# A change to a kernel

A Trainium2 kernel in raw Bass. Each change is traced through the code before it is run; then its result is given, and at the end why.

## The inputs

From the reference program:

~~~python
kernel_name = 'mk_seq_postln_d1_jaxref_r2_ef2616'
_drawn_inputs = setup_inputs
def setup_inputs(seed: int=0):
    np.random.seed(seed)
    _w = jnp.asarray
    def _L0_attn_setup():
        import jax, jax.numpy as jnp
        import numpy as np
        B, N, D = (4, 2048, 512)
        H, M = (16, 128)
        DH = D // H
        def _feature_map(t, omega):
            t_omega = jnp.einsum('bhnd,dm->bhnm', t, omega)
            norm_sq = 0.5 * jnp.sum(t * t, axis=-1, keepdims=True)
            return jnp.exp(t_omega - norm_sq)
        key = jax.random.key(seed)
        ks = jax.random.split(key, 6)
        x = jax.random.normal(ks[0], (B, N, D), dtype=jnp.float32)
        Wqkv = jax.random.normal(ks[1], (D, 3 * D), dtype=jnp.float32) * 0.02
        bqkv = jnp.zeros((3 * D,), dtype=jnp.float32)
        Wout = jax.random.normal(ks[2], (D, D), dtype=jnp.float32) * 0.02
        bout = jnp.zeros((D,), dtype=jnp.float32)
        omega = jax.random.normal(ks[3], (DH, M), dtype=jnp.float32)
        return {'x': x, 'Wqkv': Wqkv, 'bqkv': bqkv, 'Wout': Wout, 'bout': bout, 'omega': omega}
    _L0_attn_in = _L0_attn_setup()
    def _L0_ffn_setup():
        import jax, jax.numpy as jnp
        import numpy as np
        R = 64
        key = jax.random.key(seed)
        k1, k2, k3 = jax.random.split(key, 3)
        B, S, D_IN, D_OUT = (8, 2048, 512, 512)
        x = jax.random.normal(k1, (B, S, D_IN), dtype=jnp.float32)
        weight = jax.random.normal(k2, (D_OUT, D_IN), dtype=jnp.float32) * (1.0 / np.sqrt(D_IN))
        disha = jax.random.normal(k3, (R, D_OUT), dtype=jnp.float32) * 0.01
        return {'x': x, 'weight': weight, 'disha': disha}
    _L0_ffn_in = _L0_ffn_setup()
    _d = {'L0_attn_x': _L0_attn_in['x'], 'L0_attn_Wqkv': _L0_attn_in['Wqkv'], 'L0_attn_bqkv': _L0_attn_in['bqkv'], 'L0_attn_Wout': _L0_attn_in['Wout'], 'L0_attn_bout': _L0_attn_in['bout'], 'L0_attn_omega': _L0_attn_in['omega'], 'L0_ffn_weight': _L0_ffn_in['weight'], 'L0_ffn_disha': _L0_ffn_in['disha']}
    _x0 = _d['L0_attn_x']
    _d['L0_attn_x'] = jax.random.normal(jax.random.fold_in(jax.random.key(seed), 1), (8, 2048, 512), dtype=_x0.dtype)
    del _x0
    return _d
def setup_inputs(seed=0):
    import zlib
    import numpy as np
    out = dict(_drawn_inputs(seed))
    spreads = {'L0_attn_bqkv': (0.0, 0.1), 'L0_attn_bout': (0.0, 0.1)}
    factors = {}
    for name, (base, spread) in spreads.items():
        noise = np.random.default_rng([zlib.crc32(name.encode()), seed]).standard_normal(out[name].shape)
        drawn = base * np.exp(spread * noise) if base else spread * noise
        out[name] = jnp.asarray(drawn.astype(out[name].dtype))
    for name, factor in factors.items():
        out[name] = (out[name] * factor).astype(out[name].dtype)
    return out
~~~

## The kernel

This version passes the check below. Parts that the changes do not touch are left out, as marked.

~~~python
from contextlib import ExitStack
import concourse.bass as bass
from concourse import mybir
F32 = mybir.dt.float32
F16 = mybir.dt.float16
BF16 = mybir.dt.bfloat16
ALU = mybir.AluOpType
ACT = mybir.ActivationFunctionType
B, N, D = 8, 2048, 512
H, M = 16, 128
DH = D // H
P = 128
CHUNK = 512
CPB = N // CHUNK
TPC = CHUNK // P
KB = D // P
G = D // P
HPG = H // G
HALF = CHUNK // 2
W1 = DH + 1
WS = 16.0
NORM_MIN = -60000.0
STACK = 98
NORM_STEP = P // H
MOVES = 16 * (3 * HPG + 2)
LN_EPS = 1e-5
DEN_EPS = 1e-6
ORDER = """
KP0. KF7' KP0 QN' KF8' KV6' Z0' FF1'. KV7' FF1' AT2' KF9' KV8' KP1. NM6' KP1 KF10' NM7' WO2'. KV9'
WO2' AT3' QF0 KF11' KP2. Y2' KV10' Z1' KP2 QP0. KF12' KV11' QF1 QP0 WO3'. KV12' QF2 KF13' WO3' YT2'
KP3. KF14' QF3 KP3 KV13' QF4 KF15' QP1. KV14' Y3' QF5 KN QF6 QP1 FF2'. QF7 KV15' FF2' KFIN' VP0.
YT3' Z2' VP0 NM0 FF3'. FF3' NM1 VP1. AT0 NM2 VP1 QF8 Z3' KF0 NM3 QP2. QP2 KF1 WO0. KV0 QF9 WO0 KF2
VP2. AT1 KV1 QF10 Y0 VP2 KF3 QF11 WO1. QF12 YT0 KV2 QF13 WO1 QF14 QP3. KF4 QF15 XS QP3 KV3 Y1 VP3.
VP3 KV4 FF0. KF5 NM4 FF0 YT1 KV5 KF6 NM5
"""
ORDER_FIRST = """
KP0. KF4' KP0 KV3' KF5' KP1. KFIN' KV4' KF6' KP1 KV5' KF7' KP2. KV6' KF8' KP2 KV7' KF9' KP3. KV8' KF10'
# ... lines 38 to 40 left out
ORDER_K = """
KP0. KF4' KP0 KV3' KF5' KP1. KV4' KF6' KP1 KV5' KF7' KP2. KV6' KF8' KV7' KF9' KP2 KV8' KF10' KP3. KV9' KF11'
KV10' KF12' KP3 KV11' KF13' KV12' KF14' VP0. KV13' KF15' KV14' KN VP0 KV15' VP1. VP1 VP2. VP2 XS KF0
VP3. KF1 KV0 VP3 KF2 KV1 KF3 KV2
"""
ORDER_LAST = """
QN' FF1'. AT2' KF7' NM6' FF1' KV6' KF8' KV7' KF9' Z0' WO2'. KV8' NM7' KF10' KV9' WO2' AT3' KF11' Z1'
QP0. KV10' KF12' QP0 KV11' KV12' Y2' QF0 KF13' KF14' WO3'. YT2' KV13' WO3' QP1. KF15' KV14' QF1 QP1
QF2 Y3' FF2'. YT3' KV15' QF3 KFIN' FF2' QF4 QP2. QF5 QP2 QF6 QF7 Z2' QP3. NM0 QP3 NM1 FF3'. AT0 FF3'
NM2 QF8 NM3 WO0. Z3' QF9 WO0 AT1 QF10 QF11 WO1. Y0 QF12 WO1 QF13 YT0 QF14 QF15 FF0. Y1 FF0 NM4 YT1
NM5
"""
def pieces(text):
    out = []
    for word in text.split():
        kind = word.rstrip(".'0123456789")
        index = int(word[len(kind):].rstrip(".'") or 0)
        halved = kind in ("KP", "VP", "QP", "WO", "FF")
        out.append((kind, index, "first" if word.endswith(".") else "last" if halved else "all",
                    int("'" in word)))
    return out
def later(order, kinds):
    keyed = [(n + kinds.get(p[0], 0) + (0.5 if p[0] in kinds else 0), p) for n, p in enumerate(order)]
    return [p for _, p in sorted(keyed, key=lambda x: x[0])]
PE_ORDERS = [pieces(text) for text in (ORDER_FIRST, ORDER, ORDER_LAST, ORDER_K)]
ENDED = [[p for p in order if p[2] != "first"] for order in PE_ORDERS]
DVE_LAGS = {"AT": 1, "FF": 1, "KF": 1, "KP": 1, "QF": 1, "QN": 2, "QP": 1, "VP": 1, "WO": 2, "YT": 2, "Z": 1}
DVE_ORDERS = [later(order, DVE_LAGS) for order in ENDED]
SP_ORDERS = 4 * [pieces("""
XT NRQ' ST0' ST1' STK LX1 LX0 NRK ST2' ST3' LX3 LX2 STQ
""")]
A_KINDS = ("KP", "VP", "KN", "KF", "KV", "KFIN", "XS", "XT", "STK", "NRK")
Q_KINDS = ("QP", "QN", "STQ", "NRQ")
def build(nc, xt, x, wqkv, bqk, bv, wout, bout, omega, wffn, disha, out):
    ctx = ExitStack()
    with ctx:
        def sb(name, shape, dt):
            return ctx.enter_context(nc.sbuf_tensor(name, shape, dt))
        def ps(name):
            return ctx.enter_context(nc.psum_tensor(name, [P, 512], F32))
        def sem(name):
            return ctx.enter_context(nc.semaphore(name))
        wqkv_hi, wqkv_lo = (sb(f"wqkv_{s}", [P, KB, 3 * D], F16) for s in ("hi", "lo"))
        wout_hi, wout_lo = (sb(f"wout_{s}", [P, KB, D], F16) for s in ("hi", "lo"))
        wffn_hi, wffn_lo = (sb(f"wffn_{s}", [P, KB, D], F16) for s in ("hi", "lo"))
        xt_f = sb("xt_f", [P, KB, CHUNK], F32)
        xt_hi, xt_lo = (sb(f"xt_{s}", [P, CPB, KB, CHUNK], F16) for s in ("hi", "lo"))
# ... lines 88 to 91 left out
        squares = {s: sb(f"squares_{s}", [P, G, CHUNK], F32) for s in "kq"}
# ... lines 93 to 101 left out
        attn = sb("attn", [P, D], F32)
        at_hi, at_lo = (sb(f"at_{s}", [P, KB, P], F16) for s in ("hi", "lo"))
        yt_hi, yt_lo = (sb(f"yt_{s}", [P, 2, KB, P], F16) for s in ("hi", "lo"))
        rows = sb("rows", [P, TPC, D], F32)
        stats = sb("stats", [P, 2, 6], F32)
        mean_var = sb("mean_var", [P, 2, 2, 2], F32)
        rstd = sb("rstd", [P, 2, 2], F32)
        minus_half = sb("minus_half", [P, 1], F32)
        bias_qk = sb("bias_qk", [P, 2 * G], F32)
        bias_qk16 = sb("bias_qk16", [P, 2 * G], F32)
# ... lines 112 to 114 left out
        omega_s = sb("omega_s", [P, M], F16)
        norm_w = sb("norm_w", [P, 32], F32)
        ident = sb("ident", [P, P], F32)
        w_stage = q_feat[:, :, :].rearrange("p h n -> p (h n)").rearrange("p (s n) -> p s n", s=2)
        w_place = [w_stage[:, 0, 0:3 * D], w_stage[:, 1, 0:3 * D]] + \
            [squares[s][:, :, :].rearrange("p g n -> p (g n)")[:, 0:3 * D] for s in "kq"] + \
            [w_stage[:, 0, :], w_stage[:, 1, :]]
        kv_f = squares["k"][:, :, :].rearrange("p g n -> p (g n)")[:, 0:H * W1].rearrange(
# ... lines 123 to 125 left out
        kv_ps = [ps("kv_ps0"), ps("kv_ps1")]
        bank_a, bank_kf = ps("bank_a"), ps("bank_kf")
        bank_qf, bank_nm = ps("bank_qf"), ps("bank_nm")
        bank_x, bank_y = ps("bank_x"), ps("bank_y")
        def bank_of(b, c, kind, i):
            if kind in ("KP", "VP", "KN"):
                if isinstance(b, int) and b == 0:
                    return bank_x if kind == "KN" and shared(b, c) else bank_a if kind == "KN" else bank_y if i % 2 else bank_a
                return bank_a
            return bank_y if kind in ("WO", "FF") else bank_x
        def heads(bank):
            return bank[:, 0:8 * W1].rearrange("p (h w) -> p h w", w=W1)
        SETUP_JOBS = KB + 2
        names = """const_loaded w_hi w_ready pool_const dve_const setup kp_done vp_done kn_done kf_done kv_done
            k_hi k_sq k_lo v_hi_done v_lo_done kn_hi kn_lo k_exp kfl kfin fin_a fin_b fin_c k_stacked
            qp_done qn_done qf_done nm_done at_done wo_done yt_done ff_done q_hi q_sq q_lo qn_hi qn_lo
            q_exp qfl q_stacked den_done rec_done normed at_hi_done at_lo_done yt_hi_done yt_lo_done
            xb_done r1_done st1 ag1 var1 rstd1 y_done r2_done st2 ag2 var2 rstd2 z_done
            xt_loaded xt_hi_done xt_lo_done dve_waited sp_waited""".split()
        S = {n: sem(n) for n in names}
        w_loaded = [sem(f"w_loaded{n}") for n in range(SETUP_JOBS)]
        x_loaded = [sem(f"x_loaded{t}") for t in range(TPC)]
        stored = [sem(f"stored{t}") for t in range(TPC)]
        def wait(eng, name, value):
            if not isinstance(value, int) or value > 0:
                eng.wait_ge(S[name] if isinstance(name, str) else name, value)
        def chunk_of(b, c, kind, back=0):
            first = 0 if kind in A_KINDS else CPB - 1 if kind in Q_KINDS else CPB
            return CPB * b + c - back - first
        def runs(b, c, kind, back=0):
            return not isinstance(b, int) or 0 <= chunk_of(b, c, kind, back) < B * CPB
        def order_at(b, c):
            if not isinstance(b, int):
                return 1
            return 3 if b < 0 or b == 0 and c < CPB - 1 else 0 if b == 0 else 2 if b >= B else 1
        def shared(b, c):
            return order_at(b, c) == 3
        def slots(eng, orders, step):
            def slot(b, c):
                for kind, i, what, back in orders[order_at(b, c)]:
                    if runs(b, c, kind, back) and (kind != "KFIN" or (c - back) % CPB == CPB - 1):
                        step(b, c - back, kind, i, what)
            def iteration(b):
                for c in range(CPB):
                    slot(b, c)
            for b in range(B + 1):
                iteration(b)
            slot(B, CPB)
        block = ctx.enter_context(nc.Block())
        @block.sync
        def _(sp):
            def load_xt(k):
                sp.dma_start(xt_f[:, :, :], xt[k, :, :, :]).then_inc(S["xt_loaded"], 16)
# ... lines 179 to 193 left out
            def carry():
                sp.sem_inc(S["sp_waited"], 1)
            def load_x(b, c, t, n):
                tile = TPC * n + t
                wait(sp, stored[t], 16 * n)
                carry()
                sp.dma_start(rows[:, t, :], x[tile if isinstance(b, int) else sp.snap(tile), :, :]
                             ).then_inc(x_loaded[t], 16)
            def store(b, c, t, n):
                tile = TPC * n + t
                wait(sp, "z_done", tile + 1)
                carry()
                sp.dma_start(out[tile if isinstance(b, int) else sp.snap(tile), :, :], rows[:, t, :]
                             ).then_inc(stored[t], 16)
            def stack_up(s, n, name):
                def rows_of(row, t):
                    for j in range(HPG):
                        sp.dma_start(stack[s][DH * row:DH * (row + 1), :, j, :],
                                     t[DH * j:DH * (j + 1), :, :]).then_inc(S[name], 16)
# ... lines 213 to 219 left out
            def stack_norms(s, n, name):
                wait(sp, f"{s}n_lo", n + 1)
                for r in range(2):
                    sp.dma_start(stack[s][96 + r:97 + r, :, :, :].rearrange("p g j n -> p (g j) n"),
                                 half_norm[0:P:NORM_STEP, r, :]).then_inc(S[name], 16)
            def step(b, c, kind, i, what):
                kA, j, jq = 4 * b + c, 4 * b - 4 + c, 4 * b - 3 + c
                if kind == "XT":
                    n = (kA + 1) % (B * CPB)
                    n = n if isinstance(b, int) else sp.snap(n)
                    wait(sp, "xt_lo_done", kA + 1)
                    carry()
                    load_xt(n)
                elif kind == "STK":
                    stack_up("k", kA, "k_stacked")
                elif kind == "NRK":
                    stack_norms("k", kA, "k_stacked")
                elif kind == "STQ":
                    stack_up("q", jq, "q_stacked")
                elif kind == "NRQ":
                    stack_norms("q", jq, "q_stacked")
                elif kind == "LX":
                    load_x(b, c, i, j)
                elif kind == "ST":
                    store(b, c, i, j)
            slots(sp, SP_ORDERS, step)
            for t in range(TPC):
                sp.wait_ge(stored[t], 16 * B * CPB)
            sp.wait_ge(S["xt_loaded"], 16 * (B * CPB + 1))
        @block.tensor
        def _(pe):
            pe.wait_ge(S["setup"], 1)
            pe.wait_ge(S["pool_const"], 2)
            FREED = {"KP": ("k_lo", 4), "VP": ("v_lo_done", 4), "KN": ("kn_lo", 1), "QP": ("q_lo", 4),
                     "QN": ("qn_lo", 1), "AT": ("at_lo_done", 4), "YT": ("yt_lo_done", 4),
                     "WO": ("r1_done", 4), "FF": ("r2_done", 4)}
            def bank_free(b, c, kind, i):
                bank = bank_of(b, c, kind, i)
                order = ENDED[order_at(b, c)]
                at = next(n for n, p in enumerate(order) if p[:2] == (kind, i))
                there, order = c + order[at][3], order[:at]
                while not isinstance(b, int) and there > -CPB or isinstance(b, int) and CPB * b + there >= 0:
                    for k, n, _, back in reversed(order):
                        where = b + there // CPB if isinstance(b, int) else b
                        if k in FREED and bank_of(where, there % CPB, k, n) is bank and runs(b, there, k, back):
                            name, per = FREED[k]
                            wait(pe, name, per * chunk_of(b, there, k, back) + n + 1)
                            return
                    there -= 1
                    order = ENDED[order_at(b + there // CPB if isinstance(b, int) else b, there % CPB)]
            def twelve(bank, parts, what, done):
                at = [(kb, s, m) for kb in range(KB) for s, m in (("hi", "hi"), ("lo", "hi"), ("hi", "lo"))]
                for n in (range(0, 6) if what == "first" else range(6, 12)):
                    lhs, rhs = parts(*at[n])
                    last = nc.tensor.matmul(bank[:, :], lhs, rhs, start=n == 0, stop=n == 11)
                if what == "last":
                    last.then_inc(S[done], 1)
            w3, xt_p = {"hi": wqkv_hi, "lo": wqkv_lo}, {"hi": xt_hi, "lo": xt_lo}
            at_p, wo_p = {"hi": at_hi, "lo": at_lo}, {"hi": wout_hi, "lo": wout_lo}
            yt_p, wf_p = [{"hi": yt_hi[:, u, :, :], "lo": yt_lo[:, u, :, :]} for u in range(2)], {"hi": wffn_hi, "lo": wffn_lo}
            def norms(bank, done):
                for g in range(G):
                    last = nc.tensor.matmul(bank[32 * g:32 * (g + 1), :],
                                            norm_w[:, :], squares[done[0]][:, g, :], start=True, stop=True,
                                            skip_group_check=True)
                last.then_inc(S[done], 1)
            def step(b, c, kind, i, what):
# ... lines 287 to 303 left out
                elif kind == "KF":
                    t, g = i // G, i % G
                    if i == 0:
                        wait(pe, "k_stacked", MOVES * (kA + 1))
                    wait(pe, "k_exp", 16 * kA + i)
                    for jj in range(HPG):
                        last = nc.tensor.matmul(bank_kf[:, M * jj:M * (jj + 1)],
                                                stack["k"][0:STACK, g, jj, P * t:P * (t + 1)],
                                                omega_s[0:STACK, :], start=True, stop=True)
                    last.then_inc(S["kf_done"], 1)
                elif kind == "KV":
                    t, g = i // G, i % G
                    if g == 0:
                        wait(pe, "v_lo_done", TPC * kA + t + 1)
                    if i == 0 and c == 0:
                        wait(pe, "kfin", b)
                    wait(pe, "kfl", 16 * kA + i + 1)
                    for jj in range(HPG):
                        h = HPG * g + jj
# ... lines 323 to 342 left out
                elif kind == "QN":
                    wait(pe, "q_sq", G * (jq + 1))
                    bank_free(b, c, kind, i)
                    norms(bank_of(b, c, kind, i), "qn_done")
                elif kind == "QF":
                    half, pair = i // 8, i % 8
                    if i == 0:
                        wait(pe, "q_stacked", MOVES * (j + 1))
                    wait(pe, "q_exp", 16 * j + i)
                    for e in range(2):
                        hh = 2 * pair + e
                        last = nc.tensor.matmul(bank_qf[:, HALF * e:HALF * (e + 1)], omega_s[0:STACK, :],
                                                stack["q"][0:STACK, hh % G, hh // G,
                                                           HALF * half:HALF * (half + 1)],
                                                start=True, stop=True)
                    last.then_inc(S["qf_done"], 1)
                elif kind == "NM":
                    t, u = i // 2, i % 2
                    wait(pe, "qfl", 16 * j + 8 * (t // 2 + 1))
                    if i == 0:
                        wait(pe, "kfin", b)
                    wait(pe, "normed", 8 * j + i)
                    for hl in range(8):
                        h = 8 * u + hl
                        hh = G * (h % HPG) + h // HPG
                        pos = slice(P * (t % 2), P * (t % 2 + 1))
                        o = bank_nm[:, W1 * hl:W1 * (hl + 1)]
                        nc.tensor.matmul(o, q_feat_hi[:, hh, pos], kv_hi[:, h, :], start=True, stop=False)
                        nc.tensor.matmul(o, q_feat_hi[:, hh, pos], kv_lo[:, h, :], start=False, stop=False)
                        last = nc.tensor.matmul(o, q_feat_lo[:, hh, pos], kv_hi[:, h, :], start=False,
                                                stop=True)
                    last.then_inc(S["nm_done"], 1)
                elif kind in ("AT", "YT"):
                    if kind == "AT":
                        wait(pe, "normed", 8 * j + 2 * i + 2)
                    else:
                        wait(pe, "y_done", TPC * j + i + 1)
                    bank_free(b, c, kind, i)
                    src = attn[:, :] if kind == "AT" else rows[:, i, :]
                    for kb in range(KB):
                        last = nc.tensor.transpose(bank_x[:, P * kb:P * (kb + 1)],
                                                   src[:, P * kb:P * (kb + 1)], ident[:, :])
                    last.then_inc(S["at_done" if kind == "AT" else "yt_done"], 1)
                elif kind in ("WO", "FF"):
                    if what == "first":
                        wait(pe, "at_lo_done" if kind == "WO" else "yt_lo_done", TPC * j + i + 1)
                        bank_free(b, c, kind, i)
                    l, r = (at_p, wo_p) if kind == "WO" else (yt_p[i % 2], wf_p)
# ... lines 391 to 394 left out
        def _(act):
# ... lines 396 to 403 left out
            def square(s, bank, i, first_bias):
                m = first_bias + i
                nc.scalar.activation(squares[s][:, i, :], bank[:, :], ACT.Square,
                                     bias=bias_qk[:, m:m + 1], scale=1.0 / WS).then_inc(S[f"{s}_sq"], 1)
            def step(b, c, kind, i, what):
                kA, j, jq = 4 * b + c, 4 * b - 4 + c, 4 * b - 3 + c
                if kind == "KP":
                    project("k", bank_of(b, c, kind, i), kA, i, G)
                    if i == 0:
                        wait(act, "kn_done", kA)
                        if c == 1:
                            wait(act, "kfin", b)
                    square("k", bank_of(b, c, kind, i), i, G)
                elif kind == "QP":
                    project("q", bank_x, jq, i, 0)
                    if i == 0:
                        wait(act, "qn_done", jq)
                    square("q", bank_x, i, 0)
                elif kind == "VP":
                    wait(act, "vp_done", TPC * kA + i + 1)
                    if i == 0:
                        wait(act, "kv_done", 16 * kA)
                    nc.scalar.activation(v_hi[:, i, :, 0:DH],
                                         bank_of(b, c, kind, i)[:, :].rearrange("p (h d) -> p h d", d=DH),
                                         ACT.Copy).then_inc(S["v_hi_done"], 1)
                elif kind == "KF":
                    wait(act, "kf_done", 16 * kA + i + 1)
                    wait(act, "kv_done", 16 * kA + i - 1)
                    nc.scalar.activation(k_feat[:, i % 2, :], bank_kf[:, :], ACT.Exp,
                                         scale=1.0 / WS).then_inc(S["k_exp"], 1)
                elif kind == "QF":
                    wait(act, "qf_done", 16 * j + i + 1)
                    if isinstance(b, int) and j == 0 and i == 0:
                        wait(act, "w_ready", SETUP_JOBS)
                    if i % 8 == 0:
                        wait(act, "nm_done", 8 * j + i // 2)
                    pair = i % 8
                    nc.scalar.activation(q_feat[:, 2 * pair:2 * pair + 2, :],
                                         bank_qf[:, :].rearrange("p (e n) -> p e n", e=2), ACT.Exp,
                                         scale=1.0 / WS).then_inc(S["q_exp"], 1)
                elif kind == "AT":
                    wait(act, "at_done", TPC * j + i + 1)
                    wait(act, "wo_done", TPC * j + i)
                    nc.scalar.activation(at_hi[:, :, :], bank_x[:, :].rearrange("p (k n) -> p k n", k=KB),
                                         ACT.Copy).then_inc(S["at_hi_done"], 1)
                elif kind == "YT":
                    wait(act, "yt_done", TPC * j + i + 1)
                    wait(act, "ff_done", TPC * j + i - 1)
                    nc.scalar.activation(yt_hi[:, i % 2, :, :], bank_x[:, :].rearrange("p (k n) -> p k n", k=KB),
                                         ACT.Copy).then_inc(S["yt_hi_done"], 1)
            slots(act, ENDED, step)
        @block.vector
        def _(dve):
# ... lines 457 to 464 left out
            def split_x(slot, k):
                wait(dve, "xt_loaded", 16 * (k + 1))
                v.tensor_copy(xt_hi[:, slot, :, :], xt_f[:, :, :]).then_inc(S["xt_hi_done"], 1)
            def split_w(n, hi, lo):
                v.tensor_scalar(hi, w_place[n], WS, None, ALU.mult).then_inc(S["w_hi"], 1)
                dve.wait_ge(S["w_hi"], n + 1)
                v.scalar_tensor_tensor(out=lo, in0=w_place[n], scalar=WS, in1=hi, op0=ALU.mult,
                                       op1=ALU.subtract).then_inc(S["w_ready"], 1)
# ... lines 473 to 478 left out
            v.tensor_copy(omega_s[0:96, :], omega_f[0:96, :]).then_inc(S["dve_const"], 1)
            v.tensor_scalar(bias_qk16[:, :], bias_qk[:, :], WS, None, ALU.mult).then_inc(S["dve_const"], 1)
            v.tensor_scalar(bias_v16[:, :], bias_v16[:, :], WS, None, ALU.mult).then_inc(S["dve_const"], 1)
            dve.wait_ge(S["dve_const"], 11)
            v.tensor_tensor(omega_s[64:96, :], omega_f[64:96, :], omega_s[64:96, :],
                            ALU.subtract).then_inc(S["dve_const"], 1)
            dve.wait_ge(S["dve_const"], 12)
            dve.wait_ge(S["w_ready"], KB)
            v.memset(den[:, :, :], 1.0).then_inc(S["setup"], 1)
            for n, hi, lo in ((KB, wout_hi, wout_lo), (KB + 1, wffn_hi, wffn_lo)):
                dve.wait_ge(w_loaded[n], 16)
                if n == KB + 1:
                    for kb in range(KB):
                        at = w_place[n][:, D * kb:D * (kb + 1)]
                        v.tensor_tensor(at, at, attn[:, :], ALU.add).then_inc(S["dve_const"], 1)
                    dve.wait_ge(S["dve_const"], 12 + KB)
                split_w(n, *(w[:, :, :].rearrange("p k n -> p (k n)") for w in (hi, lo)))
            def stats_of(src, ln, u, before, value, s_name, a_name, v_name, n):
                dve.wait_ge(before, value)
                v.bn_stats(stats[:, ln, :], src).then_inc(S[s_name], 1)
                dve.wait_ge(S[s_name], n)
                dve.sem_inc(S["dve_waited"], 1)
                v.bn_aggr(mean_var[:, ln, u, :], stats[:, ln, :]).then_inc(S[a_name], 1)
                dve.wait_ge(S[a_name], n)
                v.tensor_scalar(mean_var[:, ln, u, 1:2], mean_var[:, ln, u, 1:2], LN_EPS, None,
                                ALU.add).then_inc(S[v_name], 1)
            def t_low(s, bank, n, i, first_bias):
                wait(dve, f"{s}_sq", G * n + i + 1)
                if i == 0:
                    wait(dve, f"{s}_stacked", MOVES * n)
                m = first_bias + i
                v.scalar_tensor_tensor(out=t_lo[s][:, i, :], in0=bank[:, :], scalar=bias_qk16[:, m:m + 1],
                                       in1=t_hi[s][:, i, :], op0=ALU.add,
                                       op1=ALU.subtract).then_inc(S[f"{s}_lo"], 1)
            def norm_parts(s, bank, n, k_moved, q_moved):
                wait(dve, f"{s}n_done", n + 1)
                wait(dve, "k_stacked", MOVES * k_moved)
# ... lines 516 to 522 left out
            def step(b, c, kind, i, what):
# ... lines 524 to 553 left out
                elif kind == "KFIN":
# ... lines 555 to 567 left out
                    for uu in range(2):
                        dst = kv_f[:, 8 * uu:8 * uu + 8, 0:DH]
                        v.tensor_tensor(dst, heads(kv_ps[uu])[:, :, 0:DH], dst, ALU.add).then_inc(S["fin_b"], 1)
                    wait(dve, "fin_b", 2 * done + 2)
                    v.tensor_copy(kv_hi[:, :, :], kv_f[:, :, :]).then_inc(S["fin_c"], 1)
                    wait(dve, "fin_c", done + 1)
                    v.tensor_tensor(kv_lo[:, :, :], kv_f[:, :, :], kv_hi[:, :, :],
                                    ALU.subtract).then_inc(S["kfin"], 1)
                elif kind == "NM":
                    t, uu = i // 2, i % 2
                    m = 8 * j + i + 1
                    wait(dve, "nm_done", m)
                    src = heads(bank_nm)
                    v.tensor_scalar(den[:, 0, :], src[:, :, DH:W1].rearrange("p h o -> p (h o)"), DEN_EPS,
                                    None, ALU.add).then_inc(S["den_done"], 1)
                    wait(dve, "den_done", m)
                    v.reciprocal(den[:, 1, :], den[:, 0, :]).then_inc(S["rec_done"], 1)
                    wait(dve, "rec_done", m)
                    if uu == 0:
                        wait(dve, "at_done", TPC * j + t)
                    v.tensor_tensor(attn[:, 256 * uu:256 * (uu + 1)].rearrange("p (h d) -> p h d", d=DH),
                                    src[:, :, 0:DH],
# ... lines 590 to 595 left out
                elif kind == "YT":
                    wait(dve, "yt_hi_done", n)
                    v.tensor_tensor(yt_lo[:, u, :, :], bank_x[:, :].rearrange("p (k n) -> p k n", k=KB),
                                    yt_hi[:, u, :, :], ALU.subtract).then_inc(S["yt_lo_done"], 1)
                elif kind == "WO":
                    wait(dve, "wo_done", n)
                    wait(dve, "xb_done", n)
                    v.scalar_tensor_tensor(out=rows[:, i, :], in0=bank_y[:, :], scalar=1.0 / WS / WS,
                                           in1=rows[:, i, :], op0=ALU.mult,
                                           op1=ALU.add).then_inc(S["r1_done"], 1)
                    stats_of(rows[:, i, :], 0, u, S["r1_done"], n, "st1", "ag1", "var1", n)
                elif kind == "Y":
                    wait(dve, "rstd1", n)
                    v.tensor_scalar(rows[:, i, :], rows[:, i, :], mean_var[:, 0, u, 0:1], rstd[:, 0, u:u + 1],
                                    ALU.subtract, ALU.mult).then_inc(S["y_done"], 1)
                elif kind == "FF":
                    wait(dve, "ff_done", n)
                    v.scalar_tensor_tensor(out=rows[:, i, :], in0=bank_y[:, :], scalar=1.0 / WS,
                                           in1=rows[:, i, :], op0=ALU.mult,
                                           op1=ALU.add).then_inc(S["r2_done"], 1)
                    stats_of(rows[:, i, :], 1, u, S["r2_done"], n, "st2", "ag2", "var2", n)
                elif kind == "Z":
                    wait(dve, "rstd2", n)
                    v.tensor_scalar(rows[:, i, :], rows[:, i, :], mean_var[:, 1, u, 0:1], rstd[:, 1, u:u + 1],
                                    ALU.subtract, ALU.mult).then_inc(S["z_done"], 1)
                elif kind == "XS":
                    wait(dve, "qp_done", G * (kA - 2))
                    split_x((c + 1) % CPB, kA + 1)
            slots(dve, DVE_ORDERS, step)
        @block.gpsimd
        def _(pool):
            nc.gpsimd.memset(ident[:, :], 0.0).then_inc(S["pool_const"], 1)
            pool.wait_ge(S["pool_const"], 1)
            nc.gpsimd.affine_select(out=ident[:, :], in_=ident[:, :], compare_op=ALU.not_equal, fill=1.0,
                                    base=0, pattern=[[-1, P]], channel_multiplier=1
# ... lines 631 to 633 left out
            def split_x_low(slot, k):
                wait(pool, "xt_hi_done", k + 1)
                for kb in range(KB):
                    last = nc.gpsimd.tensor_tensor(xt_lo[:, slot, kb, :], xt_f[:, kb, :],
                                                   xt_hi[:, slot, kb, :], ALU.subtract)
                last.then_inc(S["xt_lo_done"], 1)
            def add_bias(j, t):
                wait(pool, x_loaded[t], 16 * (j + 1))
                nc.gpsimd.tensor_tensor(rows[:, t, :], rows[:, t, :], bias_out[:, :],
                                        ALU.add).then_inc(S["xb_done"], 1)
            split_x_low(0, 0)
            BIAS_BEHIND = (("NM", 0), ("NM", 2), ("QF", 12), ("NM", 4))
            def step(b, c, kind, i, what):
                kA, j = 4 * b + c, 4 * b - 4 + c
                if kind in ("WO", "FF"):
                    ln = 0 if kind == "WO" else 1
                    wait(pool, f"var{ln + 1}", TPC * j + i + 1)
                    nc.gpsimd.tensor_tensor(rstd[:, ln, i % 2:i % 2 + 1], mean_var[:, ln, i % 2, 1:2],
                                            minus_half[:, :], ALU.pow).then_inc(S[f"rstd{ln + 1}"], 1)
                elif (kind, i) in BIAS_BEHIND:
                    add_bias(j, BIAS_BEHIND.index((kind, i)))
                elif kind == "XS":
                    split_x_low((c + 1) % CPB, kA + 1)
            slots(pool, ENDED, step)
_OUT_SHAPE = (B, N, D)
def kernel(**inputs):
# ... lines 660 to 674 left out
        "wffn": _np.ascontiguousarray(_np.asarray(inputs["L0_ffn_weight"]).T),
        "disha": _np.ascontiguousarray(inputs["L0_ffn_disha"]),
    }
    nc = _bacc.Bacc("TRN2", target_bir_lowering=False, num_devices=1)
    args = [nc.dram_tensor(n, a.shape, mybir.dt.from_np(a.dtype), kind="ExternalInput").ap()
            for n, a in arrays.items()]
    out = nc.dram_tensor("out", (n_tiles, P, D), F32, kind="ExternalOutput").ap()
# ... lines 682 to 685 left out
~~~

## The check

Each version is built for the chip and then run in the instruction-level simulator with its race detector on. The run must end, and the outputs must be finite and agree with the reference within bounds. A version can fail by a data race, a semaphore race, a deadlock, NaN or inf, wrong values, a read of memory that it has not written, or a refusal by the build. The simulator fills memory that was never written with NaN and refuses most reads of bytes that still belong to an earlier tile.

## Change 1, to the kernel above

~~~diff
--- before.py
+++ after.py
@@ -26,12 +26,12 @@
 LN_EPS = 1e-5
 DEN_EPS = 1e-6
 ORDER = """
-KP0. KF7' KP0 QN' KF8' KV6' Z0' FF1'. KV7' FF1' AT2' KF9' KV8' KP1. NM6' KP1 KF10' NM7' WO2'. KV9'
-WO2' AT3' QF0 KF11' KP2. Y2' KV10' Z1' KP2 QP0. KF12' KV11' QF1 QP0 WO3'. KV12' QF2 KF13' WO3' YT2'
-KP3. KF14' QF3 KP3 KV13' QF4 KF15' QP1. KV14' Y3' QF5 KN QF6 QP1 FF2'. QF7 KV15' FF2' KFIN' VP0.
-YT3' Z2' VP0 NM0 FF3'. FF3' NM1 VP1. AT0 NM2 VP1 QF8 Z3' KF0 NM3 QP2. QP2 KF1 WO0. KV0 QF9 WO0 KF2
-VP2. AT1 KV1 QF10 Y0 VP2 KF3 QF11 WO1. QF12 YT0 KV2 QF13 WO1 QF14 QP3. KF4 QF15 XS QP3 KV3 Y1 VP3.
-VP3 KV4 FF0. KF5 NM4 FF0 YT1 KV5 KF6 NM5
+KP0. KF7' Z0' KP0 QN' KF8' KV6' FF1'. KV7' FF1' AT2' KF9' KV8' KP1. NM6' KP1 Z1' KF10' NM7' WO2'. KV9'
+WO2' AT3' QF0 KF11' KP2. KV10' KP2 QP0. KF12' KV11' QF1 QP0 WO3'. KV12' QF2 KF13' WO3' YT2' KP3. KF14'
+QF3 KP3 KV13' QF4 KF15' QP1. KV14' QF5 KN QF6 QP1 FF2'. QF7 KV15' FF2' KFIN' VP0. YT3' VP0 QP2. NM0 Z2'
+QP2 FF3'. NM1 FF3' VP1. AT0 NM2 VP1 Z3' QF8 KF0 NM3 KF1 WO0. KV0 QF9 WO0 KF2 VP2. AT1 KV1 QF10 VP2 KF3
+QF11 WO1. QF12 YT0 KV2 QF13 WO1 QF14 QP3. KF4 QF15 XS QP3 KV3 VP3. YT1 VP3 KV4 FF0. KF5 NM4 FF0 KV5 KF6
+NM5
 """
 ORDER_FIRST = """
 KP0. KF4' KP0 KV3' KF5' KP1. KFIN' KV4' KF6' KP1 KV5' KF7' KP2. KV6' KF8' KP2 KV7' KF9' KP3. KV8' KF10'
@@ -42,13 +42,18 @@
 KP0. KF4' KP0 KV3' KF5' KP1. KV4' KF6' KP1 KV5' KF7' KP2. KV6' KF8' KV7' KF9' KP2 KV8' KF10' KP3. KV9' KF11'
 KV10' KF12' KP3 KV11' KF13' KV12' KF14' VP0. KV13' KF15' KV14' KN VP0 KV15' VP1. VP1 VP2. VP2 XS KF0
 VP3. KF1 KV0 VP3 KF2 KV1 KF3 KV2
+WM
 """
 ORDER_LAST = """
-QN' FF1'. AT2' KF7' NM6' FF1' KV6' KF8' KV7' KF9' Z0' WO2'. KV8' NM7' KF10' KV9' WO2' AT3' KF11' Z1'
-QP0. KV10' KF12' QP0 KV11' KV12' Y2' QF0 KF13' KF14' WO3'. YT2' KV13' WO3' QP1. KF15' KV14' QF1 QP1
-QF2 Y3' FF2'. YT3' KV15' QF3 KFIN' FF2' QF4 QP2. QF5 QP2 QF6 QF7 Z2' QP3. NM0 QP3 NM1 FF3'. AT0 FF3'
-NM2 QF8 NM3 WO0. Z3' QF9 WO0 AT1 QF10 QF11 WO1. Y0 QF12 WO1 QF13 YT0 QF14 QF15 FF0. Y1 FF0 NM4 YT1
-NM5
+Z0' QN' FF1'. AT2' KF7' NM6' FF1' KV6' KF8' KV7' KF9' Z1' WO2'. KV8' NM7' KF10' KV9' WO2' AT3' KF11'
+QP0. KV10' KF12' QP0 KV11' KV12' QF0 KF13' KF14' WO3'. YT2' KV13' WO3' QP1. KF15' KV14' QF1 QP1 QF2 FF2'.
+YT3' KV15' QF3 FF2' KFIN' QF4 QP2. QF5 QP2 QF6 QF7 Z2' QP3. NM0 QP3 NM1 FF3'. AT0 FF3' NM2 QF8 NM3 Z3'
+QF9 WO0. QF10 WO0 AT1 QF11 QF12 WO1. YT0 QF13 WO1 QF14 QF15 FF0. YT1 FF0 NM4 NM5
+"""
+ORDER_Q = """
+QN' Z0' FF1'. AT2' NM6' FF1' NM7' QP0. QF0 Z1' QP0 WO2'. QF1 WO2' AT3' QF2 WO3'. YT2' QF3 WO3' QP1. QF4 QP1
+FF2'. QF5 QF6 YT3' FF2' QP2. QF7 QP2 Z2' NM0 FF3'. NM1 FF3' AT0 NM2 NM3 QF8 QP3. QF9 QP3 Z3' WO0. QF10 WO0
+AT1 QF11 QF12 WO1. YT0 QF13 WO1 QF14 QF15 FF0. NM4 YT1 FF0 NM5
 """
 def pieces(text):
     out = []
@@ -62,14 +67,14 @@
 def later(order, kinds):
     keyed = [(n + kinds.get(p[0], 0) + (0.5 if p[0] in kinds else 0), p) for n, p in enumerate(order)]
     return [p for _, p in sorted(keyed, key=lambda x: x[0])]
-PE_ORDERS = [pieces(text) for text in (ORDER_FIRST, ORDER, ORDER_LAST, ORDER_K)]
+PE_ORDERS = [pieces(text) for text in (ORDER_FIRST, ORDER, ORDER_LAST, ORDER_K, ORDER_Q)]
 ENDED = [[p for p in order if p[2] != "first"] for order in PE_ORDERS]
-DVE_LAGS = {"AT": 1, "FF": 1, "KF": 1, "KP": 1, "QF": 1, "QN": 2, "QP": 1, "VP": 1, "WO": 2, "YT": 2, "Z": 1}
+DVE_LAGS = {"AT": 1, "FF": 1, "KF": 1, "KFIN": 1, "KP": 1, "QF": 1, "QN": 2, "QP": 1, "VP": 1, "WO": 1, "YT": 1}
 DVE_ORDERS = [later(order, DVE_LAGS) for order in ENDED]
-SP_ORDERS = 4 * [pieces("""
+SP_ORDERS = 5 * [pieces("""
 XT NRQ' ST0' ST1' STK LX1 LX0 NRK ST2' ST3' LX3 LX2 STQ
 """)]
-A_KINDS = ("KP", "VP", "KN", "KF", "KV", "KFIN", "XS", "XT", "STK", "NRK")
+A_KINDS = ("KP", "VP", "KN", "KF", "KV", "KFIN", "XS", "XT", "STK", "NRK", "WM")
 Q_KINDS = ("QP", "QN", "STQ", "NRQ")
 def build(nc, xt, x, wqkv, bqk, bv, wout, bout, omega, wffn, disha, out):
     ctx = ExitStack()
@@ -105,7 +110,9 @@
         rows = sb("rows", [P, TPC, D], F32)
         stats = sb("stats", [P, 2, 6], F32)
         mean_var = sb("mean_var", [P, 2, 2, 2], F32)
-        rstd = sb("rstd", [P, 2, 2], F32)
+        floor = sb("floor", [P, 2], F32)
+        rstd = sb("rstd", [P, 2], F32)
+        shift = sb("shift", [P, 2], F32)
         minus_half = sb("minus_half", [P, 1], F32)
         bias_qk = sb("bias_qk", [P, 2 * G], F32)
         bias_qk16 = sb("bias_qk16", [P, 2 * G], F32)
@@ -116,6 +123,7 @@
         norm_w = sb("norm_w", [P, 32], F32)
         ident = sb("ident", [P, P], F32)
         w_stage = q_feat[:, :, :].rearrange("p h n -> p (h n)").rearrange("p (s n) -> p s n", s=2)
+        ones = squares["q"][:, 0, 0:P]
         w_place = [w_stage[:, 0, 0:3 * D], w_stage[:, 1, 0:3 * D]] + \
             [squares[s][:, :, :].rearrange("p g n -> p (g n)")[:, 0:3 * D] for s in "kq"] + \
             [w_stage[:, 0, :], w_stage[:, 1, :]]
@@ -140,7 +148,7 @@
             k_hi k_sq k_lo v_hi_done v_lo_done kn_hi kn_lo k_exp kfl kfin fin_a fin_b fin_c k_stacked
             qp_done qn_done qf_done nm_done at_done wo_done yt_done ff_done q_hi q_sq q_lo qn_hi qn_lo
             q_exp qfl q_stacked den_done rec_done normed at_hi_done at_lo_done yt_hi_done yt_lo_done
-            xb_done r1_done st1 ag1 var1 rstd1 y_done r2_done st2 ag2 var2 rstd2 z_done
+            xb_done r1_done st1 ag1 floor_done st2 ag2 var2 rstd2 z_done w_summed w_mean w_even pool_pow
             xt_loaded xt_hi_done xt_lo_done dve_waited sp_waited""".split()
         S = {n: sem(n) for n in names}
         w_loaded = [sem(f"w_loaded{n}") for n in range(SETUP_JOBS)]
@@ -157,7 +165,13 @@
         def order_at(b, c):
             if not isinstance(b, int):
                 return 1
-            return 3 if b < 0 or b == 0 and c < CPB - 1 else 0 if b == 0 else 2 if b >= B else 1
+            if b == B:
+                return 4 if alone(b, c) else 2
+            return 3 if b < 0 or b == 0 and c < CPB - 1 else 0 if b == 0 else 1
+        def ended_in(n):
+            return ENDED[order_at(B, CPB) if n >= CPB * (B + 1) else order_at(n // CPB, n % CPB)]
+        def alone(b, c):
+            return b == B and c > 0
         def shared(b, c):
             return order_at(b, c) == 3
         def slots(eng, orders, step):
@@ -252,21 +266,26 @@
             pe.wait_ge(S["pool_const"], 2)
             FREED = {"KP": ("k_lo", 4), "VP": ("v_lo_done", 4), "KN": ("kn_lo", 1), "QP": ("q_lo", 4),
                      "QN": ("qn_lo", 1), "AT": ("at_lo_done", 4), "YT": ("yt_lo_done", 4),
-                     "WO": ("r1_done", 4), "FF": ("r2_done", 4)}
+                     "WO": ("r1_done", 4), "FF": ("z_done", 4)}
             def bank_free(b, c, kind, i):
                 bank = bank_of(b, c, kind, i)
-                order = ENDED[order_at(b, c)]
-                at = next(n for n, p in enumerate(order) if p[:2] == (kind, i))
-                there, order = c + order[at][3], order[:at]
-                while not isinstance(b, int) and there > -CPB or isinstance(b, int) and CPB * b + there >= 0:
-                    for k, n, _, back in reversed(order):
-                        where = b + there // CPB if isinstance(b, int) else b
-                        if k in FREED and bank_of(where, there % CPB, k, n) is bank and runs(b, there, k, back):
+                n = CPB * b + c
+                def before(n):
+                    order = ended_in(n)
+                    return next(((p[3], order[:k]) for k, p in enumerate(order) if p[:2] == (kind, i)), (1, []))
+                back, order = before(n)
+                if back:
+                    n += 1
+                    _, order = before(n)
+                while n >= 0:
+                    for k, m, _, back in reversed(order):
+                        there = divmod(n - back, CPB)
+                        if k in FREED and bank_of(*there, k, m) is bank and runs(*there, k):
                             name, per = FREED[k]
-                            wait(pe, name, per * chunk_of(b, there, k, back) + n + 1)
+                            wait(pe, name, per * chunk_of(*there, k) + m + 1)
                             return
-                    there -= 1
-                    order = ENDED[order_at(b + there // CPB if isinstance(b, int) else b, there % CPB)]
+                    n -= 1
+                    order = ended_in(n)
             def twelve(bank, parts, what, done):
                 at = [(kb, s, m) for kb in range(KB) for s, m in (("hi", "hi"), ("lo", "hi"), ("hi", "lo"))]
                 for n in (range(0, 6) if what == "first" else range(6, 12)):
@@ -311,6 +330,13 @@
                                                 stack["k"][0:STACK, g, jj, P * t:P * (t + 1)],
                                                 omega_s[0:STACK, :], start=True, stop=True)
                     last.then_inc(S["kf_done"], 1)
+                elif kind == "WM":
+                    if kA == 0:
+                        wait(pe, "w_summed", KB)
+                        for kb in range(KB):
+                            last = nc.tensor.matmul(bank_nm[:, :], ones, w_place[KB + 1][:, D * kb:D * (kb + 1)],
+                                                    start=kb == 0, stop=kb == KB - 1)
+                        last.then_inc(S["w_mean"], 1)
                 elif kind == "KV":
                     t, g = i // G, i % G
                     if g == 0:
@@ -348,10 +374,12 @@
                     half, pair = i // 8, i % 8
                     if i == 0:
                         wait(pe, "q_stacked", MOVES * (j + 1))
-                    wait(pe, "q_exp", 16 * j + i)
+                    paired = alone(b, c)
+                    wait(pe, "q_exp", 16 * j + (max(i - 1, 0) if paired else i))
+                    bank = bank_kf if paired and i % 2 else bank_qf
                     for e in range(2):
                         hh = 2 * pair + e
-                        last = nc.tensor.matmul(bank_qf[:, HALF * e:HALF * (e + 1)], omega_s[0:STACK, :],
+                        last = nc.tensor.matmul(bank[:, HALF * e:HALF * (e + 1)], omega_s[0:STACK, :],
                                                 stack["q"][0:STACK, hh % G, hh // G,
                                                            HALF * half:HALF * (half + 1)],
                                                 start=True, stop=True)
@@ -361,12 +389,14 @@
                     wait(pe, "qfl", 16 * j + 8 * (t // 2 + 1))
                     if i == 0:
                         wait(pe, "kfin", b)
-                    wait(pe, "normed", 8 * j + i)
+                    paired = alone(b, c)
+                    wait(pe, "normed", 8 * j + (max(i - 1, 0) if paired else i))
+                    bank = kv_ps[0] if paired and i % 2 else bank_nm
                     for hl in range(8):
                         h = 8 * u + hl
                         hh = G * (h % HPG) + h // HPG
                         pos = slice(P * (t % 2), P * (t % 2 + 1))
-                        o = bank_nm[:, W1 * hl:W1 * (hl + 1)]
+                        o = bank[:, W1 * hl:W1 * (hl + 1)]
                         nc.tensor.matmul(o, q_feat_hi[:, hh, pos], kv_hi[:, h, :], start=True, stop=False)
                         nc.tensor.matmul(o, q_feat_hi[:, hh, pos], kv_lo[:, h, :], start=False, stop=False)
                         last = nc.tensor.matmul(o, q_feat_lo[:, hh, pos], kv_hi[:, h, :], start=False,
@@ -376,7 +406,7 @@
                     if kind == "AT":
                         wait(pe, "normed", 8 * j + 2 * i + 2)
                     else:
-                        wait(pe, "y_done", TPC * j + i + 1)
+                        wait(pe, "r1_done", TPC * j + i + 1)
                     bank_free(b, c, kind, i)
                     src = attn[:, :] if kind == "AT" else rows[:, i, :]
                     for kb in range(KB):
@@ -439,8 +469,13 @@
                         wait(act, "nm_done", 8 * j + i // 2)
                     pair = i % 8
                     nc.scalar.activation(q_feat[:, 2 * pair:2 * pair + 2, :],
-                                         bank_qf[:, :].rearrange("p (e n) -> p e n", e=2), ACT.Exp,
+                                         (bank_kf if alone(b, c) and i % 2 else bank_qf)[:, :].rearrange(
+                                             "p (e n) -> p e n", e=2), ACT.Exp,
                                          scale=1.0 / WS).then_inc(S["q_exp"], 1)
+                elif kind == "Z":
+                    wait(act, "rstd2", TPC * j + i + 1)
+                    nc.scalar.activation(rows[:, i, :], bank_y[:, :], ACT.Identity, bias=shift[:, i % 2:i % 2 + 1],
+                                         scale=rstd[:, i % 2:i % 2 + 1]).then_inc(S["z_done"], 1)
                 elif kind == "AT":
                     wait(act, "at_done", TPC * j + i + 1)
                     wait(act, "wo_done", TPC * j + i)
@@ -487,21 +522,30 @@
             v.memset(den[:, :, :], 1.0).then_inc(S["setup"], 1)
             for n, hi, lo in ((KB, wout_hi, wout_lo), (KB + 1, wffn_hi, wffn_lo)):
                 dve.wait_ge(w_loaded[n], 16)
-                if n == KB + 1:
-                    for kb in range(KB):
-                        at = w_place[n][:, D * kb:D * (kb + 1)]
-                        v.tensor_tensor(at, at, attn[:, :], ALU.add).then_inc(S["dve_const"], 1)
-                    dve.wait_ge(S["dve_const"], 12 + KB)
-                split_w(n, *(w[:, :, :].rearrange("p k n -> p (k n)") for w in (hi, lo)))
-            def stats_of(src, ln, u, before, value, s_name, a_name, v_name, n):
-                dve.wait_ge(before, value)
+                if n == KB:
+                    split_w(n, *(w[:, :, :].rearrange("p k n -> p (k n)") for w in (hi, lo)))
+            v.memset(ones, 1.0 / D).then_inc(S["dve_const"], 1)
+            for kb in range(KB):
+                at = w_place[KB + 1][:, D * kb:D * (kb + 1)]
+                v.tensor_tensor(at, at, attn[:, :], ALU.add).then_inc(S["dve_const"], 1)
+            dve.wait_ge(S["dve_const"], 13 + KB)
+            dve.wait_ge(S["pool_const"], 2)
+            for kb in range(KB):
+                at = w_place[KB + 1][:, D * kb + P * kb:D * kb + P * (kb + 1)]
+                v.tensor_tensor(at, at, ident[:, :], ALU.add).then_inc(S["w_summed"], 1)
+            def even_w():
+                dve.wait_ge(S["w_mean"], 1)
+                for kb in range(KB):
+                    at = w_place[KB + 1][:, D * kb:D * (kb + 1)]
+                    v.tensor_tensor(at, at, bank_nm[:, :], ALU.subtract).then_inc(S["w_even"], 1)
+                dve.wait_ge(S["w_even"], KB)
+                split_w(KB + 1, *(w[:, :, :].rearrange("p k n -> p (k n)") for w in (wffn_hi, wffn_lo)))
+            def stats_of(src, ln, u, s_name, a_name, n):
                 v.bn_stats(stats[:, ln, :], src).then_inc(S[s_name], 1)
                 dve.wait_ge(S[s_name], n)
                 dve.sem_inc(S["dve_waited"], 1)
                 v.bn_aggr(mean_var[:, ln, u, :], stats[:, ln, :]).then_inc(S[a_name], 1)
                 dve.wait_ge(S[a_name], n)
-                v.tensor_scalar(mean_var[:, ln, u, 1:2], mean_var[:, ln, u, 1:2], LN_EPS, None,
-                                ALU.add).then_inc(S[v_name], 1)
             def t_low(s, bank, n, i, first_bias):
                 wait(dve, f"{s}_sq", G * n + i + 1)
                 if i == 0:
@@ -577,7 +621,7 @@
                     t, uu = i // 2, i % 2
                     m = 8 * j + i + 1
                     wait(dve, "nm_done", m)
-                    src = heads(bank_nm)
+                    src = heads(kv_ps[0] if alone(b, c) and i % 2 else bank_nm)
                     v.tensor_scalar(den[:, 0, :], src[:, :, DH:W1].rearrange("p h o -> p (h o)"), DEN_EPS,
                                     None, ALU.add).then_inc(S["den_done"], 1)
                     wait(dve, "den_done", m)
@@ -603,21 +647,21 @@
                     v.scalar_tensor_tensor(out=rows[:, i, :], in0=bank_y[:, :], scalar=1.0 / WS / WS,
                                            in1=rows[:, i, :], op0=ALU.mult,
                                            op1=ALU.add).then_inc(S["r1_done"], 1)
-                    stats_of(rows[:, i, :], 0, u, S["r1_done"], n, "st1", "ag1", "var1", n)
-                elif kind == "Y":
-                    wait(dve, "rstd1", n)
-                    v.tensor_scalar(rows[:, i, :], rows[:, i, :], mean_var[:, 0, u, 0:1], rstd[:, 0, u:u + 1],
-                                    ALU.subtract, ALU.mult).then_inc(S["y_done"], 1)
+                    wait(dve, "r1_done", n)
+                    wait(dve, "var2", n - 2)
+                    stats_of(rows[:, i, :], 0, u, "st1", "ag1", n)
+                    v.tensor_scalar(floor[:, u:u + 1], mean_var[:, 0, u, 1:2], LN_EPS, WS * WS * LN_EPS,
+                                    ALU.add, ALU.mult).then_inc(S["floor_done"], 1)
                 elif kind == "FF":
                     wait(dve, "ff_done", n)
-                    v.scalar_tensor_tensor(out=rows[:, i, :], in0=bank_y[:, :], scalar=1.0 / WS,
-                                           in1=rows[:, i, :], op0=ALU.mult,
-                                           op1=ALU.add).then_inc(S["r2_done"], 1)
-                    stats_of(rows[:, i, :], 1, u, S["r2_done"], n, "st2", "ag2", "var2", n)
-                elif kind == "Z":
-                    wait(dve, "rstd2", n)
-                    v.tensor_scalar(rows[:, i, :], rows[:, i, :], mean_var[:, 1, u, 0:1], rstd[:, 1, u:u + 1],
-                                    ALU.subtract, ALU.mult).then_inc(S["z_done"], 1)
+                    wait(dve, "rstd2", n - 2)
+                    stats_of(bank_y[:, :], 1, u, "st2", "ag2", n)
+                    wait(dve, "floor_done", n)
+                    v.tensor_tensor(mean_var[:, 1, u, 1:2], mean_var[:, 1, u, 1:2], floor[:, u:u + 1],
+                                    ALU.add).then_inc(S["var2"], 1)
+                elif kind == "WM":
+                    if kA == 0:
+                        even_w()
                 elif kind == "XS":
                     wait(dve, "qp_done", G * (kA - 2))
                     split_x((c + 1) % CPB, kA + 1)
@@ -645,11 +689,15 @@
             BIAS_BEHIND = (("NM", 0), ("NM", 2), ("QF", 12), ("NM", 4))
             def step(b, c, kind, i, what):
                 kA, j = 4 * b + c, 4 * b - 4 + c
-                if kind in ("WO", "FF"):
-                    ln = 0 if kind == "WO" else 1
-                    wait(pool, f"var{ln + 1}", TPC * j + i + 1)
-                    nc.gpsimd.tensor_tensor(rstd[:, ln, i % 2:i % 2 + 1], mean_var[:, ln, i % 2, 1:2],
-                                            minus_half[:, :], ALU.pow).then_inc(S[f"rstd{ln + 1}"], 1)
+                if kind == "FF":
+                    u = i % 2
+                    wait(pool, "var2", TPC * j + i + 1)
+                    wait(pool, "z_done", TPC * j + i - 1)
+                    nc.gpsimd.tensor_tensor(rstd[:, u:u + 1], mean_var[:, 1, u, 1:2], minus_half[:, :],
+                                            ALU.pow).then_inc(S["pool_pow"], 1)
+                    wait(pool, "pool_pow", TPC * j + i + 1)
+                    nc.gpsimd.tensor_scalar(shift[:, u:u + 1], mean_var[:, 1, u, 0:1], rstd[:, u:u + 1], -1.0,
+                                            ALU.mult, ALU.mult).then_inc(S["rstd2"], 1)
                 elif (kind, i) in BIAS_BEHIND:
                     add_bias(j, BIAS_BEHIND.index((kind, i)))
                 elif kind == "XS":
@@ -675,7 +723,7 @@
         "wffn": _np.ascontiguousarray(_np.asarray(inputs["L0_ffn_weight"]).T),
         "disha": _np.ascontiguousarray(inputs["L0_ffn_disha"]),
     }
-    nc = _bacc.Bacc("TRN2", target_bir_lowering=False, num_devices=1)
+    nc = _bacc.Bacc("TRN2", target_bir_lowering=False, num_devices=1, dynamic_dma_scratch_size=4096)
     args = [nc.dram_tensor(n, a.shape, mybir.dt.from_np(a.dtype), kind="ExternalInput").ap()
             for n, a in arrays.items()]
     out = nc.dram_tensor("out", (n_tiles, P, D), F32, kind="ExternalOutput").ap()
~~~

### Trace

1. Hunks in order.
 - ORDER, ORDER_LAST: pieces moved, Y dropped. ORDER_K gains `WM`. ORDER_Q is new. DVE_LAGS: KFIN added, WO 2 to 1, YT 2 to 1, Z removed.
 - Buffers: `rstd` [P,2], new `floor`, `shift`; `ones` aliases `squares["q"]`.
 - Semaphores: var1, rstd1, y_done, r2_done removed; floor_done, w_summed, w_mean, w_even, pool_pow added.
 - `order_at`, `ended_in`, `alone`; FREED for FF becomes z_done; `bank_free` rewritten.
 - PE: WM into bank_nm; paired QF (bank_kf) and NM (kv_ps[0]); YT waits r1_done.
 - ACT: Z is now an Identity reading bank_y.
 - DVE: setup sums, `even_w`, WO, FF. Pool: pow then shift. DMA scratch 4096.

2. Are the orders complete across slots? ORDER holds KF7'..15' with KF0..6, KV6'..15' with KV0..5, QF0..15, NM6',7' with NM0..5, Z0'..3', FF1'..3' with FF0. ORDER_LAST has KF7'..15', KV6'..15' and the same primed set for the rest. ORDER_Q primes QN, FF1-3, AT2-3, NM6-7, WO2-3, YT2-3, Z0-3, matching LAST. `slot(B, CPB)` takes order 4; unprimed kinds have chunk 32 there and do not run, primed ones have chunk 31. Nothing is lost or doubled. Between the halves of each PE group no piece uses the same bank: "QP2. NM0 Z2' QP2" has bank_x against bank_nm, "VP0. YT3' VP0" has bank_a against bank_x.

3. Does the new `bank_free` find the last user? Step gets c minus back, so n is the piece's own chunk slot. If that slot's order has it primed or lacks it, n becomes the next slot, and the prefix before it is scanned backwards. Example: WO2' in ORDER scans back to FF1' on bank_y, and waits z_done 4j+2. The FF reader chain is DVE bn_stats, var2, pool rstd2, ACT Z, z_done, so both readers of bank_y are finished. Closed.

4. Weight setup. w_place[KB+1] is the second half of q_feat. `dve.wait_ge(S["w_ready"], KB)` precedes the memset of `ones`, so jobs 2 and 3 no longer need squares. dve_const was 12; memset plus four adds gives 17, and the wait is 13+KB = 17. pool_const 2 covers the affine_select of ident. Four w_summed increments meet `wait(pe, "w_summed", KB)`. The F32 matmul puts the column mean, over all 512 input rows, into bank_nm. `even_w` waits w_mean, subtracts, waits w_even 4, then splits; w_hi is 5 after job KB and 6 here, as n+1 wants. One PSUM input per instruction, legal by the Trainium skill's PSUM page.

5. Is that staging overwritten too soon? ACT's first QF waits `w_ready` SETUP_JOBS, i.e. 6, given only after even_w's split. PE's later QF waits q_exp, so PE's first NM write to bank_nm and first FF read of wffn are behind it as well. `ones` is overwritten by the first QP square at (0,3); ACT project lines are left out, but the square needs QP output, and the skill has matmuls complete in program order, so WM at (0,0) is read already. WM runs only for kA = 0, and each DVE/PE pair meets once.

6. Arithmetic. With A' = A minus column means, A = W + I + disha part, r1·A' equals (r1 − mean)·A. LN2 of rstd1 times that is (p − mean_p)/sqrt(var_p + eps(var1+eps)), with p scaled by WS. `floor` is (var1 + LN_EPS)·WS²·LN_EPS. shift = −mean·rstd, and Z is rstd·p + shift. Identity lands at column D·kb + P·kb + p, which is row kb·128+p. Correct.

7. Two-slot buffers on LN. WO0 of chunk j waits var2 ≥ 4j−1, FF2 of the chunk before, already earlier on DVE; WO2 needs 4j+1, FF0. FF waits rstd2 n−2 before rewriting mean_var[1,u]; pool waits z_done 4j+i−1 before rewriting rstd and shift, and pool_pow between its two instructions. rows[i]: PE's YT read is finished at yt_done, DVE's statistics before var2, Z writes after rstd2, SP stores after z_done. Closed.

8. Could ACT's Z make a ring? Middle slot: Z1' follows KP1 and precedes KF10' on ACT. DVE with lag 1 does FF1 ahead of AT2 and NM6; pool FF1 waits Z0, earlier on ACT. PE blocks at WO2' until Z1, and nothing Z1 needs sits behind WO2'. Z2' needs FF2, which precedes QP2 on DVE. Z3' sits before QF8 while DVE does NM1, QP2, FF3, NM2: QP2's square precedes Z3' on ACT. ACT's QF8 waits nm_done of NM3, and PE reaches NM3 past QF8 and KF0 without needing that exp. Pool add_bias at NM0 waits LX0, behind ST1' and STK, neither needing Z2.

9. Tail slots. At (B,1), QF1 writes bank_kf: the last KF exp is ordered through `kfl` 16kA+16 at KV15. QF i waits q_exp 16j+i−1, just what frees i−2; for i = 1 it is 16j, covering QF15. NM1 writes kv_ps[0] after NM0's wait on kfin 8, given after KFIN's reads. NM6' at slot 2 has c = 1, so alone holds for all three engines; NM6' at slot 1 has c = 0, unpaired for all. In ORDER_Q on DVE, NM7 stands before FF1, and PE issues FF1 before NM7, so no ring.

10. Is `den` reused too early? nm_done m no longer implies normed m−1 for paired NM, so it no longer orders reciprocal's write of den[:,1] after the preceding multiply (its tail lines left out). That is write-after-read on one queue, with DVE's own wait for den_done m, raised after that multiply, in between. The earlier kernel had the same form: DVE Z0 read mean_var[1,0] and DVE FF2's bn_aggr overwrote it, with DVE's own waits for r2_done and st2, raised after Z0, in between. The skill's warning concerns read-after-write, which keeps den_done and rec_done here. A small doubt remains.

11. Legality and space. Identity takes [P,1] bias and scale; Pool touches only SBUF. Buffers grow by 8 bytes a partition before padding, and scratch shrinks; the DMAs in print are on SP, which the skill gives as HWDGE without SBUF rings.

12. Weighing: no certain fault. The riskiest new access is ACT's Z on bank_y against the next WO, closed by `"FF": ("z_done", 4)`; the den reuse is the remaining doubt. The forecast is a pass.

Verdict before the run: it passes the check (chance of passing: 82 in 100).

### Result

The version deadlocked.

~~~text
DeadlockException: Deadlock detected!
simulate(): machine quiescent with 7 timeline(s) still parked — deadlock:
  Core 0: DVE waits for PE, PE waits for DVE.
  Core 0: DVE is stuck at I-43529 (TensorScalarPtr, kernel.py:625): nm_done (Sem128) is 236 and must be >= 237. PE I-29234 (Matmult, kernel.py:402) would add 1, but comes 24 instructions after I-29210, where PE is stuck; 19 more instructions would add to it.
  Core 0: PE is stuck at I-29210 (EventSemaphore, just before kernel.py:400): qfl (Sem139) is 479 and must be >= 480. DVE I-43536 (TensorTensor, kernel.py:596) would add 1, but comes 4 instructions after I-43529, where DVE is stuck; 32 more instructions would add to it.
  Core 0: SP is stuck at I-2062 (DMACopy, kernel.py:237): qn_lo (Sem137) is 30 and must be >= 31. DVE I-43559 (TensorScalarPtr, kernel.py:564) would add 1, but comes 17 instructions after I-43529, where DVE is stuck; 1 more instruction would add to it.
  Core 0: PL is stuck at I-45002 (EventSemaphore, just before kernel.py:696): var2 (Sem155) is 116 and must be >= 117. DVE I-43553 (TensorTensor, kernel.py:660) would add 1, but comes 14 instructions after I-43529, where DVE is stuck; 11 more instructions would add to it.
  Core 0: ACT is stuck at I-34983 (EventSemaphore, just before kernel.py:487): yt_done (Sem131) is 117 and must be >= 118. PE I-29240 (Matmult, kernel.py:413) would add 1, but comes 29 instructions after I-29210, where PE is stuck; 10 more instructions would add to it.
~~~

## Trying a fix

DVE waits at NM for `nm_done` 237 = 8·29 + 4 + 1, which is NM4 of chunk 29, in slot (8, 1), the first that uses ORDER_Q. PE stands before those matmuls, waiting for `qfl` 480 = 16·29 + 16, so it needs DVE's QF15; the value is 479. That increment comes 4 instructions behind DVE's NM4. The new text `QF14 QF15 FF0. NM4` leaves QF15 and NM4 adjacent in ENDED, since `FF0.` is dropped. With `"QF": 1`, `later` gives QF15 the key n + 1.5 and NM4 n + 1, so DVE takes NM4 first. SP, Pool and ACT wait behind the pair. At least one ended piece must stand between QF15 and NM4. ORDER_LAST already ends `YT1 FF0 NM4 NM5`; copying that leaves the lags alone. In the other orders, QF7 before NM0 and QF15 before NM4 have enough distance.

~~~diff
--- before.py
+++ after.py
@@ -54,5 +54,5 @@
 QN' Z0' FF1'. AT2' NM6' FF1' NM7' QP0. QF0 Z1' QP0 WO2'. QF1 WO2' AT3' QF2 WO3'. YT2' QF3 WO3' QP1. QF4 QP1
 FF2'. QF5 QF6 YT3' FF2' QP2. QF7 QP2 Z2' NM0 FF3'. NM1 FF3' AT0 NM2 NM3 QF8 QP3. QF9 QP3 Z3' WO0. QF10 WO0
-AT1 QF11 QF12 WO1. YT0 QF13 WO1 QF14 QF15 FF0. NM4 YT1 FF0 NM5
+AT1 QF11 QF12 WO1. YT0 QF13 WO1 QF14 QF15 FF0. YT1 FF0 NM4 NM5
 """
 def pieces(text):
~~~

DVE's tail becomes QF15, YT1, NM4, FF0, NM5, so `qfl` 480 is given before NM4 waits. PE's YT1 needs WO1's `r1_done` and YT0's `yt_lo_done`, both earlier on DVE, and its bank_x is apart from FF0's bank_y. Pool's FF0 now precedes the bias add at NM4, and DVE's FF0 needs neither. The rest of ORDER_Q, walked on every engine, shows no ring. What remains is a race the deadlock hid, such as the reuse of `den` in paired NM. Chance of passing: 84 in 100.

The patched version passed the check.

The run confirms the cycle and that nothing behind it deadlocks or races in the simulator; the patched version was not run on a chip. The patch cures the fault. The lines of DVE's QF step, which raise `qfl`, are left out of the print: that the missing increment is QF15's rests on the count in the message and on the sorted order, and the walk of the rest of `ORDER_Q` could not cover the waits in the lines left out. The patch gives up NM4 between the two halves of FF0 on PE; YT1 stays there. "At least one ended piece must stand between QF15 and NM4" holds only while the QF lag stands: with `"QF": 0`, QF15's key n + 0.5 would also precede NM4.

## Why change 1 failed

A position in the text binds PE, but DVE follows the sorted keys, so a lagged producer needs distance from an unlagged consumer; this comes from `later`. Before the change, the last slots used `ORDER_LAST`, where "Y1 FF0" stood between QF15 and NM4. The Trainium skill adds that VectorE's queue is strict FIFO and that matmuls start and complete in program order. Both streams would wait for ever on a chip as well, by these rules; not run there.

The trace in hindsight. Step 9 went wrong: "In ORDER_Q on DVE, NM7 stands before FF1, and PE issues FF1 before NM7, so no ring." What it says of the positions of NM7 and FF1 holds, but it tested one pair in the new order and let "no ring" stand for the whole. Step 8 traced rings only in the middle order, and step 2 checked `ORDER_Q` for missing pieces, not for DVE's order against `qfl`. Two details were also wrong, without effect on the result. In step 8, Pool's FF1 waits `z_done` 4j, which is Z3 of the chunk before, not Z0. In step 2, the chunk numbers at `slot(B, CPB)` do not hold for `Q_KINDS`: QN' has chunk 32 and QP 33, and neither runs.

Sorting each new order with `later` and holding the result against `wait(pe, "qfl", 16 * j + 8 * (t // 2 + 1))` would have shown the cycle before the run.

The doubt of step 10 about `den` is not the fault; the patched version has the same lines and passes.

To carry over. When a change adds or edits a piece order from which lagged engine orders are derived, compute each engine's sorted order and check every wait that crosses engines against it, especially where a lagged producer stands right before an unlagged consumer.
